# A change to a kernel

A Trainium2 kernel in raw Bass. Each change is traced through the code before it is run; then its result is given, and at the end why.

## The inputs

From the reference program:

~~~python
kernel_name = 'mk_gnn_resnorm_d4_gnn_r64_3ea19b'
~~~

The reference program's inputs, by name, type and shape:

~~~text
x: float32 [100000, 64]
src: int32 [50000]
dst: int32 [50000]
edge_attr_16: float32 [50000, 16]
L0_gnn_W: float32 [64, 64]
L0_gnn_c: float32 [1]
L1_gnn_W1_1: float32 [64, 64]
L1_gnn_W2_1: float32 [64, 64]
L1_gnn_W1_2: float32 [64, 64]
L1_gnn_W2_2: float32 [64, 64]
L2_gnn_W: float32 [64, 256]
L2_gnn_att_src: float32 [1, 4, 64]
L2_gnn_att_dst: float32 [1, 4, 64]
L2_gnn_bias: float32 [64]
L3_gnn_W: float32 [64, 64]
L3_gnn_a: float32 [144, 1]
~~~

## The kernel

This version passes the check below. Parts that the changes do not touch are left out, as marked.

~~~python
import itertools
import math
from contextlib import ExitStack
import concourse.bass as bass
from concourse import mybir
F32 = mybir.dt.float32
I32 = mybir.dt.int32
BF16 = mybir.dt.bfloat16
F16 = mybir.dt.float16
ALU = mybir.AluOpType
ACT = mybir.ActivationFunctionType
AX = mybir.AxisListType
P = 128
D = 64
# ... lines 15 to 41 left out
EPS, CLIP, LN_EPS, SLOPE = 1e-15, 0.98, 1e-5, 0.2
# ... lines 43 to 62 left out
class Engine:
    def __init__(self, sem, names):
        self.sem, self.names, self.next = sem, names.split(), 0
# ... lines 66 to 183 left out
def set_up(nc, g, w, sem):
    ctx = ExitStack()
    with ctx:
# ... lines 187 to 207 left out
        with nc.Block() as block:
            @block.gpsimd
            def _(gp):
# ... lines 211 to 214 left out
                gp.memset(g.eps[:, :], EPS)
# ... lines 216 to 231 left out
            def _(sp):
# ... lines 233 to 237 left out
                for a in range(2):
                    half = slice(a * D, (a + 1) * D)
                    load(w0[half, :], w.L0_W[:, :])
                    load(w3[half, :], w.L3_W[:, :])
                    load(w_att[half, :, :], w.L2_W.rearrange("k (h d) -> k h d", h=HEADS))
                    for q in range(2):
                        load(g.w_heads[half, q, :], w.L2_W[:, (2 * q + a) * D:(2 * q + a + 1) * D])
                    load(w1[half, :], w.L1_W1_1[:, :])
                    load(w12[half, :], w.L1_W1_2[:, :])
                    load(g.w_conv1[half, :], (w.L1_W1_1, w.L1_W2_1)[a][:, :])
                    load(g.w_conv2[half, :], (w.L1_W1_2, w.L1_W2_2)[a][:, :])
                for a, x in enumerate((w.L2_att_dst, w.L2_att_src)):
                    load(att[:, a, :, :].rearrange("p h d -> p (h d)"), x.rearrange("a h d -> a (h d)").to_broadcast([P, HEADS * D]))
                load(a3[:, 0, :], w.L3_a[D:2 * D, :].rearrange("k a -> a k").to_broadcast([P, D]))
                load(a3[:, 1, :], w.L3_a[0:D, :].rearrange("k a -> a k").to_broadcast([P, D]))
                load(g.bias[:, :], w.L2_bias.rearrange("(a d) -> a d", a=1).to_broadcast([P, D]))
                load(g.c_cols[:, 0:1], w.L0_c.rearrange("(a d) -> a d", a=1).to_broadcast([P, 1]))
                assert n == w.loads, n
            @block.tensor
            def _(pe):
                pe.wait_ge(const, 2)
                pe.wait_ge(loaded, 16 * w.loads)
                pe.matmul(colsum[:, :], lhsT=ones[:, :], rhs=w0[0:D, :], start=True, stop=True).then_inc(pe_done, 1)
            @block.vector
            def _(v):
                n = 0
                def step(instruction):
                    nonlocal n
                    n += 1
                    instruction.then_inc(dve, 1)
                    v.wait_ge(dve, n)
                v.wait_ge(loaded, 16 * w.loads)
                v.wait_ge(const, 2)
                v.wait_ge(pe_done, 1)
                v.tensor_copy(g.k_row[:, :], colsum[:, :])
                step(v.tensor_copy(prod0[:, 1, :], w0[:, :]))
                step(v.tensor_tensor(prod0[:, 0, :], w0[:, :], g.k_row[:, :], ALU.mult))
                step(v.tensor_reduce(sum0[:, :], prod0[:, :, :], AX.X, ALU.add))
                for a in range(2):
                    half = slice(a * D, (a + 1) * D)
                    v.tensor_copy(g.w0_pair[half, a, 0:D], w0[half, :])
                    v.tensor_copy(g.w00_pair[half, a, :], w0[half, :])
                    v.tensor_copy(g.w0_pair[half, a, D:D + 2], sum0[half, :])
                    v.memset(g.w0_pair[half, a, D + 2:], 1.0)
                step(v.tensor_reduce(g.k_cols[:, 0:1], g.k_row[:, :], AX.X, ALU.add))
                step(v.tensor_tensor(prod0[:, 0, :], g.k_row[:, :], g.k_row[:, :], ALU.mult))
                step(v.tensor_reduce(g.k_cols[:, 1:2], prod0[:, 0, :], AX.X, ALU.add))
                step(v.tensor_scalar(g.k_cols[:, 0:1], g.k_cols[:, 0:1], EPS, None, ALU.mult))
                step(v.tensor_scalar(g.k_cols[:, 1:2], g.k_cols[:, 1:2], EPS * EPS, None, ALU.mult))
                step(v.tensor_tensor(prod[:, :, :, :].rearrange("p a h d -> p a (h d)"), att[:, :, :, :].rearrange("p a h d -> p a (h d)"),
                                     w_att[:, :, :].rearrange("p h d -> p (h d)").unsqueeze(1).to_broadcast([P, 2, HEADS * D]), ALU.mult))
                step(v.tensor_reduce(summed[:, :, :], prod[:, :, :, :], AX.X, ALU.add))
                step(v.tensor_reduce(mean[:, :], w_att[:, :, :].rearrange("p h d -> p d h"), AX.X, ALU.add))
                step(v.tensor_scalar(mean[:, :], mean[:, :], 1.0 / HEADS, None, ALU.mult))
                step(v.tensor_scalar(g.w_heads[:, :, :], g.w_heads[:, :, :], 1.0 / HEADS, None, ALU.mult))
                for i, rows in enumerate((mean[:, :], g.bias[:, :], w3[:, :], g.w_conv2[:, :], g.w_heads[:, 0, :], g.w_heads[:, 1, :], w12[:, :])):
                    step(v.tensor_reduce(row_means[:, i:i + 1], rows, AX.X, ALU.add))
                step(v.tensor_scalar(row_means[:, :], row_means[:, :], 1.0 / D, None, ALU.mult))
                for i, (centred, rows) in enumerate(((mean[:, :], mean[:, :]), (g.bias[:, :], g.bias[:, :]), (w3_centred[:, :], w3[:, :]),
                                                     (g.w_conv2[:, :], g.w_conv2[:, :]), (g.w_heads[:, 0, :], g.w_heads[:, 0, :]),
                                                     (g.w_heads[:, 1, :], g.w_heads[:, 1, :]), (w12[:, :], w12[:, :]))):
                    step(v.tensor_scalar(centred, rows, row_means[:, i:i + 1], None, ALU.subtract))
                step(v.tensor_tensor(prod3[:, :, :], a3[:, :, :], w3[:, :].unsqueeze(1).to_broadcast([P, 2, D]), ALU.mult))
                step(v.tensor_reduce(sum3[:, :], prod3[:, :, :], AX.X, ALU.add))
                for a in range(2):
                    half = slice(a * D, (a + 1) * D)
                    v.tensor_copy(g.w2_pair[half, a, 0:8], summed[half, :, :].rearrange("p a h -> p (a h)"))
                    v.tensor_copy(g.w2_pair[half, a, 8:], mean[half, :])
                    v.tensor_copy(g.a3_pair[half, a, :], sum3[half, :])
                    v.tensor_copy(g.w3_pair[half, a, :], w3_centred[half, :])
                    v.tensor_copy(g.w1_pair[half, a, :], w1[half, :])
                    v.tensor_copy(g.w12_pair[half, a, :], w12[half, :])
                c = g.cs
                v.wait_ge(pooled, 1)
                step(v.reciprocal(c["1/sqrt"], c["sqrt"]))
                step(v.tensor_scalar(c["clip"], c["1/sqrt"], CLIP, None, ALU.mult))
                step(v.tensor_scalar(c["-2c"], c["c"], -2.0, None, ALU.mult))
                step(v.tensor_tensor(c["c*c"], c["c"], c["c"], ALU.mult))
    sem.clear()
def factors(nc, g, sem):
# ... lines 318 to 324 stand in the diff
            A[x] = node[x][:, :, :].rearrange("p c j -> p (c j)")
        for i, x in enumerate(("yk", "sy", "sf")):
            A[x] = g.tails[:, :, :, i].rearrange("p c j -> p (c j)")
        to_act, from_act, dve = sem("fa_to_act"), sem("fa_from_act"), sem("fa_dve")
        asked = []
        with nc.Block() as block:
            @block.vector
            def _(v):
                n = 0
                def step(instruction):
                    nonlocal n
                    n += 1
                    instruction.then_inc(dve, 1)
                    v.wait_ge(dve, n)
                def ts(out, x, a, op, b=None, op2=None):
                    if op2 is None:
                        step(v.tensor_scalar(A[out], A[x], a, None, op))
                    else:
                        step(v.tensor_scalar(A[out], A[x], a, b, op, op2))
                def tt(out, x, y, op):
                    step(v.tensor_tensor(A[out], A[x], A[y], op))
                def stt(out, x, a, y, op, op2):
# ... lines 347 to 415 stand in the diff
                tt("t", "sg", "yn", ALU.mult)
                tt("nh2", "t", "t", ALU.mult)
# ... lines 418 to 431 stand in the diff
            def _(a):
                for i, (out, x, f, scale, bias) in enumerate(asked):
                    a.wait_ge(to_act, i + 1)
                    a.activation(A[out], A[x], f, bias=bias, scale=c["sqrt"] if scale == "sqrt" else scale).then_inc(from_act, 1)
    sem.clear()
def place(nc, g, x, sem):
    ctx = ExitStack()
    with ctx:
        def sb(label, shape, dt=F32):
            return ctx.enter_context(nc.sbuf_tensor(f"pl_{label}", shape, dt))
        xin, row, x1 = sb("x", [P, 4, GROUP, D]), sb("row", [P, 4, GROUP, D + 4]), sb("x1", [P, 4, GROUP, D + 1])
        centred, squares, small = sb("centred", [P, 4, GROUP, D]), sb("squares", [P, 2, GROUP, D]), sb("small", [P, 4, 4, GROUP])
        loaded, stored, x1_stored = (sem.quad(f"pl_{q}") for q in ("loaded", "stored", "x1_stored"))
        ones = sem("pl_ones")
        shifted, spread = Engine(sem("pl_shifted"), "shift centre"), Engine(sem("pl_spread"), "sum var inverse")
        tailed, squared, rooted, scaled = (Engine(sem(f"pl_{q}"), q) for q in ("tails", "squares", "root", "x1"))
        def per_node(name, n):
            return g.node[name][:, bass.ds(n, 1), :].rearrange("p a j -> p j a")
        def per(a):
            return a.unsqueeze(2).to_broadcast([P, GROUP, D])
        with nc.Block() as block:
            @block.sync
            def _(sp):
                def body(c0, c1, c2):
                    if c0:
                        h = c0.slot
                        if not (isinstance(c0.n, int) and c0.n < 4):
                            sp.wait_ge(shifted.sem, shifted.after(c0.n - 4, "centre"))
                            sp.nop(nofuse=True)
                        if isinstance(c0.n, int) and c0.n == CH - 1:
                            sp.dma_start(flat(xin[0:TAIL, h, :, :]), x[(CH - 1) * NODES:N, :]
                                         .rearrange("(p j) k -> p (j k)", j=GROUP)).then_inc(loaded[h], 16)
                        else:
                            sp.dma_start(flat(xin[:, h, :, :]), chunk_rows(x, c0.n, D)).then_inc(loaded[h], 16)
                    if c2:
                        sp.wait_ge(shifted.sem, shifted.after(c2.n, "shift"))
                        sp.nop(nofuse=True)
                        sp.wait_ge(tailed.sem, tailed.after(c2.n, "tails"))
                        sp.nop(nofuse=True)
                        sp.dma_start(chunk_rows(g.T0, c2.n, D + 4), flat(row[:, c2.slot, :, :])).then_inc(stored[c2.slot], 16)
                stages(sp, CH, 4, 2, body, tail=1)
                for h in range(4):
                    sp.wait_ge(stored[h], len(range(h, CH, 4)) * 16)
            @block.scalar
            def _(a):
                def body(c0, c1, c2, c3):
                    if c2:
                        n, h = c2.n, c2.slot
                        a.wait_ge(spread.sem, spread.after(n, "inverse"))
                        rooted.done(a.activation(small[:, h, 3, :], small[:, h, 2, :], ACT.Sqrt), "root")
                    if c1:
                        n, h, b = c1.n, c1.slot, c1.slot % 2
                        a.wait_ge(stored[h], c1.k * 16)
                        for i, name in enumerate(("nh2", "s1", "zs", "ez")):
                            last = a.activation(row[:, h, :, D + i:D + i + 1], per_node(name, n), ACT.Copy)
                        tailed.done(last, "tails")
                        a.wait_ge(shifted.sem, shifted.after(n, "centre"))
                        if not (isinstance(n, int) and n < 2):
                            a.wait_ge(spread.sem, spread.after(n - 2, "sum"))
                        squared.done(a.activation(squares[:, b, :, :], centred[:, h, :, :], ACT.Square), "squares")
                    if c3:
                        n, h = c3.n, c3.slot
                        a.wait_ge(ones, 1)
                        a.wait_ge(scaled.sem, scaled.after(n, "x1"))
                        a.dma_start(chunk_rows(g.X1, n, D + 1), flat(x1[:, h, :, :])).then_inc(x1_stored[h], 16)
                stages(a, CH, 4, 3, body)
                for h in range(4):
                    a.wait_ge(x1_stored[h], len(range(h, CH, 4)) * 16)
            @block.vector
            def _(v):
                v.memset(x1[:, :, :, D:], 1.0).then_inc(ones, 1)
                def body(c0, c1, c2, c3):
                    if c1:
                        n, h = c1.n, c1.slot
                        v.wait_ge(loaded[h], (c1.k + 1) * 16)
                        v.wait_ge(stored[h], c1.k * 16)
                        shifted.done(v.tensor_tensor(row[:, h, :, 0:D], xin[:, h, :, :], per_node("shift", n).to_broadcast([P, GROUP, D]), ALU.add), "shift")
                        if not (isinstance(n, int) and n < 4):
                            v.wait_ge(scaled.sem, scaled.after(n - 4, "x1"))
                        shifted.done(v.tensor_tensor(centred[:, h, :, :], xin[:, h, :, :], per_node("centre", n).to_broadcast([P, GROUP, D]), ALU.add), "centre")
# ... lines 512 to 519 left out
                    if c3:
                        n, h = c3.n, c3.slot
                        v.wait_ge(rooted.sem, rooted.after(n, "root"))
# ... lines 523 to 545 left out
def sort_edges(nc, g, src, dst, l3_a, attr, x, sem):
# ... lines 547 to 549 left out
    with whole:
        words = whole.enter_context(nc.sbuf_tensor("sort_words", [P, ORDERS, 3, COLS], F32))
        ctx = ExitStack()
        with ctx:
# ... lines 554 to 580 left out
            turn_act, turn_pe = Engine(sem("pr_act"), "xt n2"), Engine(sem("pr_pe"), "turn")
# ... lines 582 to 592 left out
            with nc.Block() as block:
                @block.sync
                def _(sp):
# ... lines 596 to 604 left out
                    def body(c0):
                        if c0:
                            h = c0.slot
                            if not (isinstance(c0.n, int) and c0.n < 4):
                                sp.wait_ge(turn_act.sem, turn_act.after(c0.n - 4, "n2"))
# ... lines 610 to 741 left out
                def _(a):
# ... lines 743 to 747 left out
                    for n in range(CH + 1):
                        for k in turn_at(n):
                            land(k)
                        if n < CH:
# ... lines 752 to 755 left out
                            turn_act.done(a.activation(xt[:, b, :, :].rearrange("p q m -> p (q m)"), x_turned[:, :],
                                                       ACT.Identity, bias=g.eps[:, :]), "xt")
                            a.wait_ge(x_loaded[h], (n // 4 + 1) * 16)
                            if n >= 2:
                                a.wait_ge(turn_act.sem, turn_act.after(n - 2, "n2"))
                            for j in range(GROUP):
                                last = a.activation(squares[:, 0, b, j, :], xin[:, h, j, :], ACT.Square, bias=g.eps[:, :],
                                                    accum_out=g.node["n2"][:, n, j:j + 1])
                            turn_act.done(last, "n2")
# ... lines 765 to 778 left out
def attend_edges(nc, g, name, s, kind, others, target, sem):
# ... lines 780 to 789 left out
    with ctx:
# ... lines 791 to 858 left out
        with nc.Block() as block:
# ... lines 860 to 953 left out
            def _(v):
# ... lines 955 to 960 left out
                def body(*c):
                    gather, attending, adding, end = c[0], c[1], c[2], c[3]
                    if kind == "heads" and c[5]:
                        norm(c[5], J)
# ... lines 965 to 1003 left out
                def loop_logs(c, count):
# ... lines 1005 to 1026 left out
                    logs_dve.done(v.tensor_tensor(logs[:, b, 0, 0:count], tops, most, ALU.subtract), "r0")
                    logs_dve.done(v.tensor_tensor(logs[:, b, 1, 0:count], q[1], most, ALU.subtract), "r1")
# ... lines 1029 to 1050 left out
                def norm(c, count):
# ... lines 1052 to 1120 left out
                def weigh(c):
# ... lines 1122 to 1125 left out
                    dve.done(v.tensor_tensor(lows[:, b, 0, :, :], top[:, h, 0:J, :], top[:, h, 1:, :], ALU.subtract), "fall")
# ... lines 1127 to 1129 left out
                    dve.done(v.tensor_tensor(lows[:, b, 1, :, :], score[:, b, :, :], top[:, h, 1:, :], ALU.subtract), "rise")
# ... lines 1131 to 1176 left out
                def rises_of(c):
# ... lines 1178 to 1186 left out
                    end_dve.done(v.tensor_tensor(fin[:, 0, :, :], tops, most[:, 0, :, :], ALU.subtract), "f1")
                    end_dve.done(v.tensor_tensor(fin[:, 1, :, :], own_loop, most[:, 0, :, :], ALU.subtract), "f2")
# ... lines 1189 to 1247 left out
                v.tensor_tensor(fix[:, 2, :], head[:, TOP:], fix[:, 1, :], ALU.subtract)
                fix_dve.done(v.tensor_tensor(rises[:, :, :], rises[:, :, :], fix[:, 1, :].unsqueeze(2).to_broadcast([P, H, P]), ALU.subtract), "less")
# ... lines 1250 to 1269 left out
                if kind == "heads":
# ... lines 1271 to 1283 left out
                    norm(c, 1)
# ... lines 1285 to 1292 left out
            def _(a):
# ... lines 1294 to 1329 left out
                def loop_products(c, count):
                    n, h = c.n, c.slot
                    a.wait_ge(end_dve.sem, end_dve.after(n, "alpha"))
                    for j in range(count):
                        for q in range(H):
                            last = a.activation(z[:, 1, j, q * D:(q + 1) * D], mine[:, h, j, 8:], ACT.Copy, scale=share[:, 1, j, q:q + 1])
# ... lines 1336 to 1349 left out
                def roots(c, count):
# ... lines 1351 to 1354 left out
                    rooted.done(a.activation(small[:, 3, 0:count], small[:, 2, 0:count], ACT.Sqrt))
# ... lines 1356 to 1454 left out
    def after(self, n, q=0):
# ... lines 1456 to 1467 left out
def attend_edges0(nc, g, sem):
# ... lines 1469 to 1472 left out
    with ctx:
# ... lines 1474 to 1502 left out
        dve = Engine(sem(f"{name}_dve"), "prod dot ss dots a c1 c2 nn den rden f1 f2 t1 t2 ma rn2 rd rr low clip lndiff score keep top fall fallen rise")
        act = Engine(sem(f"{name}_act"), "square root ln1 ln2 ex")
# ... lines 1505 to 1507 left out
        ball_act = Engine(sem(f"{name}_ball_act"), "low exp above z sq root tanh")
        centre = Engine(sem(f"{name}_centre"), "total centre spread var inverse")
# ... lines 1510 to 1517 left out
        with nc.Block() as block:
# ... lines 1519 to 1560 left out
            def _(v):
# ... lines 1562 to 1602 left out
                def products(c):
# ... lines 1604 to 1635 left out
                    dve.done(v.tensor_tensor(big[:, 1, :, :], other_y[b][:, :, :], per(tmp[:, 10, :]), ALU.mult), "t2")
                    need("t2")
# ... lines 1638 to 1651 left out
                def clipped(c):
                    v.wait_ge(act.sem, act.after(c.n, "root"))
                    dve.done(v.tensor_scalar(tmp[:, 16, :], tmp[:, 15, :], CLIP, None, ALU.min), "clip")
                def distances(c):
# ... lines 1656 to 1659 left out
                    dve.done(v.tensor_tensor(tmp[:, 19, :], tmp[:, 18, :], tmp[:, 17, :], ALU.subtract), "lndiff")
                    need(dve, "lndiff")
                    dve.done(v.tensor_scalar(score[:, b, :], tmp[:, 19, :], cs["1/sqrt"], None, ALU.mult), "score")
# ... lines 1663 to 1667 left out
                    dve.done(v.tensor_tensor(lows[:, b, 0, :], top[:, h, 0:J], top[:, h, 1:], ALU.subtract), "fall")
                    need(dve, "fall")
                    dve.done(v.tensor_tensor(lows[:, b, 0, :], lows[:, b, 0, :], pen, ALU.min), "fallen")
                    dve.done(v.tensor_tensor(lows[:, b, 1, :], score[:, b, :], top[:, h, 1:], ALU.subtract), "rise")
# ... lines 1672 to 1706 left out
                def shares(c, count):
# ... lines 1708 to 1722 left out
                    share.done(v.tensor_scalar(q[:, 2, :], q[:, 1, :], cs["sqrt"], None, ALU.mult), "rc")
# ... lines 1724 to 1738 left out
                def factor(c, count):
# ... lines 1740 to 1743 left out
                    v.wait_ge(ball_act.sem, ball_act.after(n, "root"))
                    ball.done(v.tensor_scalar(q[:, 2, :], q[:, 1, :], cs["clip"], None, ALU.max), "zm")
# ... lines 1746 to 1748 left out
                    ball.done(v.tensor_scalar(q[:, 4, :], q[:, 3, :], cs["clip"], None, ALU.mult), "zf")
# ... lines 1750 to 1755 left out
                def on_ball(c, count):
# ... lines 1757 to 1764 left out
                    ball.done(v.tensor_scalar(q[:, 10, :], q[:, 9, :], cs["1/sqrt"], None, ALU.mult), "s3")
# ... lines 1766 to 1773 left out
                def centred(c, count):
# ... lines 1775 to 1779 left out
                    centre.done(v.tensor_reduce(q[:, 0, :], rows, AX.X, ALU.add), "total")
                    v.wait_ge(centre.sem, centre.after(n, "total"))
                    centre.done(v.scalar_tensor_tensor(out=rows, in0=per(q[:, 0, :], count), scalar=-1.0 / D, in1=rows, op0=ALU.mult, op1=ALU.add), "centre")
                def variances(c, count):
                    n, b = c.n, c.slot % 2
                    q = norm_t[:, b, :, 0:count]
                    def need(step):
                        v.wait_ge(centre.sem, centre.after(n, step))
                    v.wait_ge(y_squared.sem, y_squared.after(n))
                    centre.done(v.tensor_reduce(q[:, 1, :], y_squares[:, 0:count, :], AX.X, ALU.add), "spread")
                    need("spread")
                    centre.done(v.tensor_scalar(q[:, 2, :], q[:, 1, :], 1.0 / D, LN_EPS, ALU.mult, ALU.add), "var")
                    need("var")
                    centre.done(v.reciprocal(q[:, 3, :], q[:, 2, :]), "inverse")
                def x1_rows(c, count):
# ... lines 1795 to 1801 left out
                    v.wait_ge(centre.sem, centre.after(n, "centre"))
# ... lines 1803 to 1818 left out
                v.tensor_tensor(fix[:, 2:3], head[:, TOP:], fix[:, 1:2], ALU.subtract)
                fix_dve.done(v.tensor_tensor(rises[:, :], rises[:, :], fix[:, 1:2].to_broadcast([P, P]), ALU.subtract), "less")
# ... lines 1821 to 1841 left out
            def _(a):
                a.wait_ge(set_up, 1)
                def body(*c):
# ... lines 1845 to 1862 left out
                    if c[2]:
                        n = c[2].n
                        a.wait_ge(dve.sem, dve.after(n, "low"))
                        act.done(a.activation(tmp[:, 15, :], tmp[:, 14, :], ACT.Sqrt), "root")
                        a.wait_ge(dve.sem, dve.after(n, "clip"))
                        act.done(a.activation(tmp[:, 17, :], tmp[:, 16, :], ACT.Ln, bias=1.0, scale=1.0), "ln1")
                        act.done(a.activation(tmp[:, 18, :], tmp[:, 16, :], ACT.Ln, bias=1.0, scale=-1.0), "ln2")
# ... lines 1870 to 1901 left out
                def exponents(c, count):
# ... lines 1903 to 1909 left out
                    ball_act.done(a.activation(low[:, 0:count, :], att[:, 0:count, :], ACT.Relu, scale=-1.0), "low")
                    need("low")
                    ball_act.done(a.activation(exps[:, 0:count, :], low[:, 0:count, :], ACT.Exp, scale=-1.0), "exp")
                    ball_act.done(a.activation(above[:, 0:count, :], att[:, 0:count, :], ACT.Relu), "above")
                def z_rows(c, count):
# ... lines 1915 to 1918 left out
                    ball_act.done(a.activation(z[:, 0:count, :], elu[:, 0:count, :], ACT.Identity, bias=g.eps[:, :]), "z")
                    a.wait_ge(ball_act.sem, ball_act.after(n, "z"))
                    ball_act.done(a.activation(z_squares[:, 0:count, :], z[:, 0:count, :], ACT.Square), "sq")
                def z_root(c, count):
                    a.wait_ge(ball.sem, ball.after(c.n, "z2"))
                    ball_act.done(a.activation(ball_t[:, 1, 0:count], ball_t[:, 0, 0:count], ACT.Sqrt), "root")
                def z_tanh(c, count):
                    a.wait_ge(ball.sem, ball.after(c.n, "zn"))
                    ball_act.done(a.activation(ball_t[:, 7, 0:count], ball_t[:, 5, 0:count], ACT.Tanh, scale=cs["sqrt"]), "tanh")
                def y_squares_of(c, count):
                    n, b = c.n, c.slot % 2
                    a.wait_ge(centre.sem, centre.after(n, "centre"))
                    if begun(c, 1):
                        a.wait_ge(centre.sem, centre.after(n - 1, "spread"))
                    y_squared.done(a.activation(y_squares[:, 0:count, :], y[:, b, 0:count, :], ACT.Square))
                def roots(c, count):
# ... lines 1935 to 1937 left out
                    rooted.done(a.activation(row[:, h, 0:count, D:], small[:, h, 4, 0:count].unsqueeze(2), ACT.Sqrt), "rso")
                    a.wait_ge(centre.sem, centre.after(n, "inverse"))
                    rooted.done(a.activation(norm_t[:, b, 4, 0:count], norm_t[:, b, 3, 0:count], ACT.Sqrt), "rstd")
# ... lines 1941 to 1988 left out
def convolve_edges1(nc, g, sem):
    name, s, W, RING, SKEW = "e1", 1, D + 1, 4, 4
    ctx = ExitStack()
    with ctx:
# ... lines 1993 to 2025 left out
        root, x_copied, h_slot, g2_made = (Step(sem(f"{name}_{q}")) for q in ("root", "x_copied", "h_slot", "g2_made"))
        evac, slot_turned, slot_product = Step(sem(f"{name}_evac"), 8), Step(sem(f"{name}_slot_turned"), 2), Step(sem(f"{name}_slot_product"))
        t1, m1, t2, m2, t3, m3 = (Step(sem(f"{name}_{q}"), 2) for q in ("t1", "m1", "t2", "m2", "t3", "m3"))
# ... lines 2029 to 2033 left out
        with nc.Block() as block:
# ... lines 2035 to 2128 left out
            def _(v):
# ... lines 2130 to 2183 left out
                def degrees(c, count):
                    n, h, b = c.n, c.slot, c.slot % 2
                    if begun(c, 2):
                        v.wait_ge(root.sem, root.after(n - 2))
# ... lines 2188 to 2190 left out
                def both_parts(c, count):
# ... lines 2192 to 2194 left out
                    v.wait_ge(root.sem, root.after(n))
# ... lines 2196 to 2254 left out
                def node_bias(c):
# ... lines 2256 to 2258 left out
                    b2_done.done(v.tensor_tensor(rows, rows, g.bias[:, :].unsqueeze(1).to_broadcast([P, 2 * GROUP, D]), ALU.add))
# ... lines 2260 to 2280 left out
            def _(a):
# ... lines 2282 to 2287 left out
                def body(*c):
                    c0, c1, c2, c3, c4 = c
                    if c3:
# ... lines 2291 to 2294 left out
                        n_root.done(a.activation(small[:, 3, :, :], small[:, 2, :, :], ACT.Sqrt))
# ... lines 2296 to 2301 left out
                    for chunk, turn, product, tile in ((c2, t2, m2, h1_t), (c4, t3, m3, x2_t), (c1, t1, m1, x1_t)):
# ... lines 2303 to 2334 left out
                def relu_rows(c, q):
                    n, b = c.n, c.slot % 2
                    a.wait_ge(m1.sem, m1.after(n, q))
                    if q == 0 and begun(c, 2):
                        a.wait_ge(g2_done.sem, g2_done.after(n - 2))
                        a.wait_ge(t2.sem, t2.after(n - 2, 1))
                    relu.done(a.activation(h1[:, b, q, :, :], h1_of[:, :, :], ACT.Relu))
                def degree_roots(c, count):
                    n, b = c.n, c.slot % 2
                    a.wait_ge(slot_degree.sem, slot_degree.after(n, "inverse"))
                    root.done(a.activation(g.rsi[:, bass.ds(n * J, count)], degree[:, b, 1, 0:count], ACT.Sqrt))
# ... lines 2346 to 2373 left out
            def _(t):
# ... lines 2375 to 2377 left out
                def body(*c):
                    c0, c1, c2, c3, c4 = c
                    n = round_of(c)
                    for q in range(2):
                        if c2:
                            t.wait_ge(relu.sem, relu.after(c2.n, q))
                            free(n, q)
                            turn_pairs(t2, q, h1[:, c2.slot % 2, q, :, :])
# ... lines 2386 to 2453 left out
def convolve_edges2(nc, g, sem):
    name, s, RING, SKEW = "e2", 1, 4, 6
    ctx = ExitStack()
    with ctx:
# ... lines 2458 to 2491 left out
        with nc.Block() as block:
# ... lines 2493 to 2567 left out
            def _(v):
# ... lines 2569 to 2573 left out
                def body(*c):
                    if c[4]:
                        norm(c[4], J)
# ... lines 2577 to 2637 left out
                def norm(c, count):
# ... lines 2639 to 2663 left out
                def closing(c, count):
# ... lines 2665 to 2678 left out
                    close.done(v.tensor_tensor(b2[:, h, :, :], b2[:, h, :, :], g.bias[:, :].unsqueeze(1).to_broadcast([P, J, D]), ALU.add), "b2")
# ... lines 2680 to 2721 left out
                norm(FIX, 1)
# ... lines 2723 to 2731 left out
            def _(a):
# ... lines 2733 to 2739 left out
                def body(*c):
                    if c[4]:
                        roots(c[4], J)
                    if c[2]:
# ... lines 2744 to 2747 left out
                        n_rooted.done(a.activation(n_small[:, 3, :, :], n_small[:, 2, :, :], ACT.Sqrt))
# ... lines 2749 to 2783 left out
                def roots(c, count):
# ... lines 2785 to 2788 left out
                    rooted.done(a.activation(small[:, 3, 0:count], small[:, 2, 0:count], ACT.Sqrt))
# ... lines 2790 to 2890 left out
def own_scores(nc, g, name, s, own, heads, sem):
    ctx = ExitStack()
    with ctx:
# ... lines 2894 to 2899 left out
        with nc.Block() as block:
            @block.vector
            def _(v):
# ... lines 2903 to 2915 left out
                steps.done(v.tensor_tensor(ends[:, :, :], own[:, 0:T, :], ends[:, :, :], ALU.subtract), "ends")
# ... lines 2917 to 2928 left out
def finish_edges(nc, g, out_rows, sem):
# ... lines 2930 to 2932 left out
    with ctx:
# ... lines 2934 to 2977 left out
        with nc.Block() as block:
# ... lines 2979 to 3057 left out
            def _(v):
# ... lines 3059 to 3063 left out
                def body(ahead, *c):
                    if c[5]:
                        norm(c[5], J)
# ... lines 3067 to 3110 left out
                def weigh(c):
# ... lines 3112 to 3117 left out
                    dve.done(v.tensor_tensor(lows[:, 0, :], top[:, h, 0:J], top[:, h, 1:], ALU.subtract), "fall")
                    need("fall")
                    dve.done(v.tensor_tensor(lows[:, 0, :], lows[:, 0, :], g.pen[s][:, bass.ds(n * J, J)], ALU.min), "fallen")
                    dve.done(v.tensor_tensor(lows[:, 1, :], score[:, :], top[:, h, 1:], ALU.subtract), "rise")
# ... lines 3122 to 3145 left out
                def close_logs(c, count):
# ... lines 3147 to 3154 left out
                    logs_dve.done(v.tensor_tensor(logs[:, 0, 0:count], sum_tops, most, ALU.subtract), "r0")
                    logs_dve.done(v.tensor_tensor(logs[:, 1, 0:count], tops, most, ALU.subtract), "r1")
# ... lines 3157 to 3189 left out
                def norm(c, count):
# ... lines 3191 to 3201 left out
                def out_slots(c, count):
                    n, h, b = c.n, c.slot, c.slot % 2
                    v.wait_ge(rooted.sem, rooted.after(n))
                    scale = small[:, 3, 0:count].unsqueeze(2).to_broadcast([P, count, D])
                    if count == J:
                        v.wait_ge(out_kept[h], c.k * 16)
                        out_made.done(v.tensor_tensor(out[:, h, :, :], y[:, b, :, :], scale, ALU.mult))
                    else:
                        v.tensor_tensor(fixed[:, 0:D].unsqueeze(1), y[:, b, 0:1, :], scale, ALU.mult).then_inc(set_up, 1)
# ... lines 3211 to 3260 left out
                v.tensor_tensor(fix[:, 2:3], head[:, D + 1:], fix[:, 1:2], ALU.subtract)
                fix_dve.done(v.tensor_scalar(rises[:, :], rises[:, :], fix[:, 1:2], None, ALU.subtract), "less")
# ... lines 3263 to 3273 left out
                norm(FIX, 1)
# ... lines 3275 to 3282 left out
            def _(a):
                def body(*c):
                    if c[5]:
                        roots(c[5], J)
                    if c[4]:
# ... lines 3288 to 3291 left out
                        n_rooted.done(a.activation(n_small[:, 3, :], n_small[:, 2, :], ACT.Sqrt))
# ... lines 3293 to 3343 left out
                def roots(c, count):
# ... lines 3345 to 3348 left out
                    rooted.done(a.activation(small[:, 3, 0:count], small[:, 2, 0:count], ACT.Sqrt))
# ... lines 3350 to 3418 left out
def gnn_kernel(nc, x, src, dst, edge_attr_16, L0_gnn_W, L0_gnn_c, L1_gnn_W1_1, L1_gnn_W2_1, L1_gnn_W1_2,
# ... lines 3420 to 3438 left out
    with ctx:
# ... lines 3440 to 3454 left out
        g.bias, g.k_row, g.k_cols = sb("bias", [P, D]), sb("k_row", [P, D]), sb("k_cols", [P, 2])
        g.c_cols, g.eps = sb("c_cols", [P, 8]), sb("eps", [P, 1])
        g.cs = {q: g.c_cols[:, i:i + 1] for i, q in enumerate(("c", "sqrt", "1/sqrt", "clip", "-2c", "c*c"))}
# ... lines 3458 to 3463 left out
        g.node = {q: of_nodes.enter_context(nc.sbuf_tensor(f"node_{q}", [P, CH, GROUP], F32)) for q in
                  "n2 y2 nh2 s1 zs ez shift centre".split()}
# ... lines 3466 to 3496 left out
~~~

## The check

Each version is built for the chip and then run in the instruction-level simulator with its race detector on. The run must end, and the outputs must be finite and agree with the reference within bounds. A version can fail by a data race, a semaphore race, a deadlock, NaN or inf, wrong values, a read of memory that it has not written, or a refusal by the build. The simulator fills memory that was never written with NaN and refuses most reads of bytes that still belong to an earlier tile.

## Change 1, to the kernel above

~~~diff
--- before.py
+++ after.py
@@ -318,7 +318,7 @@
     ctx = ExitStack()
     with ctx:
         node, c = g.node, g.cs
-        names = "n fs zeta a pn pc yn sp b t t2 m u s sg".split()
+        names = "n fs zeta a pn pc yn sp b t t2 m u s sg ln0 ln1".split()
         tile = {x: ctx.enter_context(nc.sbuf_tensor(f"fa_{x}", [P, CH * GROUP], F32)) for x in names}
         A = {x: tile[x][:, :] for x in names}
         for x in ("n2", "y2", "nh2", "s1", "zs", "ez", "shift", "centre"):
@@ -347,69 +347,65 @@
                     step(v.scalar_tensor_tensor(out=A[out], in0=A[x], scalar=a, in1=A[y], op0=op, op1=op2))
                 def inv(out, x):
                     step(v.reciprocal(A[out], A[x]))
-                def on_act(out, x, f, scale=1.0, bias=0.0):
+                def ask(out, x, f, scale=1.0, bias=0.0):
                     asked.append((out, x, f, scale, bias))
                     v.sem_inc(to_act, 1)
+                def on_act(out, x, f, scale=1.0, bias=0.0):
+                    ask(out, x, f, scale, bias)
                     v.wait_ge(from_act, len(asked))
-                def clip_factor(out, norm, limit):
-                    ts("t", norm, limit, ALU.max)
-                    inv("t", "t")
-                    ts(out, "t", limit, ALU.mult)
+                def root(out, x):
+                    on_act(out, x, ACT.Sqrt)
                 def artanh(out, x):
+                    ask("ln0", x, ACT.Ln, 1.0, 1.0)
+                    ask("ln1", x, ACT.Ln, -1.0, 1.0)
                     tt("t", x, x, ALU.mult)
                     ts("t2", "t", 1 / 15, ALU.mult, 1 / 13, ALU.add)
                     for d in (11, 9, 7, 5, 3, 1):
                         tt("t2", "t2", "t", ALU.mult)
                         ts("t2", "t2", 1 / d, ALU.add)
                     tt("t2", "t2", x, ALU.mult)
-                    on_act("t", x, ACT.Ln, 1.0, 1.0)
-                    on_act("u", x, ACT.Ln, -1.0, 1.0)
-                    tt("t", "t", "u", ALU.subtract)
-                    ts("t", "t", 0.5, ALU.mult)
                     ts("m", x, 0.25, ALU.is_lt)
                     tt("t2", "t2", "m", ALU.mult)
-                    ts("m", x, 0.25, ALU.is_ge)
+                    ts("m", x, 0.25, ALU.is_ge, 0.5, ALU.mult)
+                    v.wait_ge(from_act, len(asked))
+                    tt("t", "ln0", "ln1", ALU.subtract)
                     tt("t", "t", "m", ALU.mult)
                     tt(out, "t", "t2", ALU.add)
-                on_act("n", "n2", ACT.Sqrt)
-                clip_factor("fs", "n", CLIP)
-                tt("n", "n", "fs", ALU.mult)
+                root("n", "n2")
+                ts("fs", "n", CLIP, ALU.min)
+                ask("a", "fs", ACT.Tanh)
                 inv("s", "n")
-                on_act("n", "n", ACT.Tanh)
-                tt("a", "n", "s", ALU.mult)
-                tt("a", "a", "fs", ALU.mult)
+                ts("centre", "sf", -1.0 / D, ALU.mult, EPS, ALU.add)
+                v.wait_ge(from_act, len(asked))
+                tt("a", "a", "s", ALU.mult)
                 inv("s", "a")
                 ts("shift", "s", EPS, ALU.mult, EPS, ALU.add)
-                ts("centre", "sf", -1.0 / D, ALU.mult, EPS, ALU.add)
                 tt("s", "a", "a", ALU.mult)
                 tt("t", "s", "n2", ALU.mult)
                 tt("u", "a", "sf", ALU.mult)
                 stt("t", "u", 2 * EPS, "t", ALU.mult, ALU.add)
-                ts("t", "t", D * EPS * EPS, ALU.add, 0.0, ALU.max)
-                on_act("pn", "t", ACT.Sqrt)
-                clip_factor("pc", "pn", CLIP)
-                tt("pn", "pn", "pc", ALU.mult)
+                ts("pc", "t", D * EPS * EPS, ALU.add, 0.0, ALU.max)
+                ask("pn", "pc", ACT.Sqrt)
                 tt("t", "s", "y2", ALU.mult)
                 tt("u", "a", "yk", ALU.mult)
                 stt("t", "u", 2 * EPS, "t", ALU.mult, ALU.add)
                 ts("t", "t", g.k_cols[:, 1:2], ALU.add)
                 ts("t", "t", 0.0, ALU.max)
-                on_act("yn", "t", ACT.Sqrt)
-                tt("sp", "a", "sy", ALU.mult)
-                ts("sp", "sp", g.k_cols[:, 0:1], ALU.add)
-                ts("s", "pn", c["sqrt"], ALU.mult, 0.9, ALU.min)
+                root("yn", "t")
+                ts("s", "pn", CLIP, ALU.min)
+                ts("s", "s", c["sqrt"], ALU.mult, 0.9, ALU.min)
                 artanh("b", "s")
                 inv("s", "pn")
                 tt("b", "b", "s", ALU.mult)
-                tt("b", "b", "pc", ALU.mult)
                 ts("b", "b", c["1/sqrt"], ALU.mult)
                 tt("n", "b", "yn", ALU.mult)
-                clip_factor("fs", "n", c["clip"])
-                tt("n", "n", "fs", ALU.mult)
+                ts("fs", "n", c["clip"], ALU.min)
+                ask("fs", "fs", ACT.Tanh, "sqrt")
                 inv("s", "n")
-                on_act("n", "n", ACT.Tanh, "sqrt")
-                tt("n", "n", "s", ALU.mult)
-                tt("n", "n", "fs", ALU.mult)
+                tt("sp", "a", "sy", ALU.mult)
+                ts("sp", "sp", g.k_cols[:, 0:1], ALU.add)
+                v.wait_ge(from_act, len(asked))
+                tt("n", "fs", "s", ALU.mult)
                 tt("n", "n", "b", ALU.mult)
                 ts("sg", "n", c["1/sqrt"], ALU.mult)
                 tt("s1", "sg", "a", ALU.mult)
@@ -418,14 +414,12 @@
                 tt("u", "sg", "sp", ALU.mult)
                 stt("t", "u", 2 * EPS, "nh2", ALU.mult, ALU.add)
                 ts("t", "t", D * EPS * EPS, ALU.add, 0.0, ALU.max)
-                on_act("n", "t", ACT.Sqrt)
-                clip_factor("fs", "n", CLIP)
-                tt("n", "n", "fs", ALU.mult)
-                ts("s", "n", c["sqrt"], ALU.mult, 0.9, ALU.min)
+                root("n", "t")
+                ts("s", "n", CLIP, ALU.min)
+                ts("s", "s", c["sqrt"], ALU.mult, 0.9, ALU.min)
                 artanh("b", "s")
                 inv("s", "n")
-                tt("b", "b", "s", ALU.mult)
-                tt("zeta", "b", "fs", ALU.mult)
+                tt("zeta", "b", "s", ALU.mult)
                 tt("zs", "zeta", "s1", ALU.mult)
                 ts("ez", "zeta", EPS, ALU.mult)
             @block.scalar
~~~

### Trace

1. The diff, in order.
   - `names` gains `ln0` and `ln1`: two `[P, CH * GROUP]` F32 SBUF tiles.
   - `on_act` splits into `ask` (append, `v.sem_inc(to_act, 1)`) and a wait. `clip_factor` goes and `root` is added.
   - `artanh` asks for both Ln before the series and waits later. The 0.5 moves into mask `m`.
   - First block: `n`, `fs`, `a`, `s` rewritten, Tanh goes into `a`, `centre` moves under it.
   - `pn`/`pc`: Sqrt from `pc` into `pn` without an immediate wait. `yn` uses `root`.
   - `sp` moves under the second Tanh, which runs in place in `fs`.
   - Last block: `n`, `s`, `b`, `zeta` without `fs`.

2. Names. The removed `clip_factor` had four callers: `fs` from `n`, `pc` from `pn`, `fs` with `c["clip"]`, and the last `fs`. Each is deleted in the diff, and the unchanged lines between the hunks call only `tt`. `root` and `ask` are defined before use. The scalar block runs `for i, (out, x, f, scale, bias) in enumerate(asked)`, and `ask` appends tuples in that same order. Nothing dangles.

3. The semaphores by count. The requests are numbered: 1 Sqrt n; 2 Tanh a; 3 Sqrt pn; 4 Sqrt yn; 5, 6 Ln; 7 Tanh fs; 8 Sqrt n; 9, 10 Ln. ScalarE waits `a.wait_ge(to_act, i + 1)`, and each activation adds one to `from_act`.
   The vector waits are `from_act` at 1, 2, 4, 6, 7, 8 and 10. Request 3 has no wait of its own, and the wait for 4 covers it.
   Could a wait be met by a different increment? Each wait asks for every increment requested so far, so no later activation can supply the count. Could ScalarE wait for ever? The vector queue issues all requests counted in each wait before that wait. Totals agree at 10 and 10.

4. Does `sem_inc`, which is no datapath operation, fire before a producing vector write lands? Every datapath operation in this block goes through `step`, with `instruction.then_inc(dve, 1)` followed by `v.wait_ge(dve, n)`. The producer has therefore completed before the increment is reached. For request 5, the last writer of `s` is the second `ts("s", "s", c["sqrt"], ...)`, which is stepped. The PSUM page of the Trainium skill warns that a trailing sequencer increment is no completion signal; here the `dve` wait supplies completion.

5. Request 2 in flight: ScalarE reads `fs` and writes `a`. The vector engine runs `inv("s", "n")` and `ts("centre", "sf", ...)`, touching `n`, `s`, `sf` and `centre`. None is `fs` or `a`. `v.wait_ge(from_act, len(asked))` asks for 2 before `tt("a", "a", "s", ALU.mult)`. `a` has no earlier reader. Disjoint and closed.

6. Request 3 in flight: ScalarE reads `pc` and writes `pn`. The vector engine writes `t` and `u`, reading `s`, `y2`, `a`, `yk` and `k_cols`. The old code asked the square root from `t`, which the next line overwrites. Does the new one still read `t`? No: `ts("pc", "t", D * EPS * EPS, ALU.add, 0.0, ALU.max)` puts the input in `pc`, not touched again. The first use of `pn` is `ts("s", "pn", CLIP, ALU.min)`, after `root("yn", "t")` waited for 4. The value of `s` in `tt("t", "s", "y2", ...)` is still `a*a`.

7. Requests 5 and 6 in flight: ScalarE reads `s` twice and writes `ln0` and `ln1`. The vector series reads `s` and writes `t`, `t2` and `m` only. Shared reads are harmless. The wait for 6 precedes `tt("t", "ln0", "ln1", ALU.subtract)`, so both tiles have been written before their first read. `s` is overwritten by `inv("s", "pn")` only after that wait.
   On the second call, request 9 writes `ln0` anew. The old reader is the stepped subtraction, far before the ninth `sem_inc`, so write-after-read is ordered through `to_act`.

8. Request 7 in flight: `ask("fs", "fs", ACT.Tanh, "sqrt")`. ScalarE reads and writes `fs`; the vector engine does `inv("s", "n")` and the two `sp` lines, reading `n`, `a`, `sy` and `k_cols`. The wait for 7 precedes `tt("n", "fs", "s", ALU.mult)`. Does moving `sp` lose its input? `a` is not written after its first block, and `sp` is first read at `tt("u", "sg", "sp", ...)`, later. Closed.

9. Algebra, with L = CLIP. Old `fs` = L/max(n, L), so the clipped norm is min(n, L).
   - First: old a = tanh(min)/min × fs. Since fs = min/n, this is tanh(min)/n, which the new lines compute. With n = 8: old 0.753/0.98 × 0.1225 = 0.0941; new 0.753/8 = 0.0941.
   - `b`: old artanh/min(pn) × pc equals artanh/pn. The 0.9 bound still applies after `c["sqrt"]`.
   - `n`: old tanh(sqrt·min)/min × fs equals the new tanh/n; the limit is `c["clip"]` = CLIP/sqrt, and min with it is the same clip.
   - `zeta`: artanh over the unclipped n, the same reduction.
   Roundings change by a few units only.

10. The mask: old (ln0 − ln1) × 0.5 × [x ≥ 0.25]; new (ln0 − ln1) × (0.5 × [x ≥ 0.25]). The `ts` argument order `(out, x, a, op, b, op2)` makes is_ge the first operation and mult the second. At x = 0.9 the logs are of 1.9 and 0.1, finite, so the zero mask times the log yields no NaN. Small x goes by the series as before.
   Does dropping the clip bring a new zero divisor? min(n, CLIP) is zero exactly when n is, so no reciprocal becomes infinite that was finite.

11. Operands. Vector scalars are immediates or `[P, 1]` SBUF columns already used as such, and min takes the same `c["clip"]` that max took. Ln keeps bias 1.0 and scales ±1.0. All tiles are F32 in SBUF over all partitions. The two added tiles join fourteen of the same size; `CH` and `GROUP` are in lines left out, so no total can be formed. The growth is one seventh of this stage's `fa_` tiles, released with its context.

12. Weighing: no fault was found in ordering, counts or values. The riskiest new access is ScalarE writing `pn` from `pc` with no wait of its own, closed by the wait for 4 inside `root("yn", "t")`. The remaining doubt is the unseen space total. The forecast is a pass.

Verdict before the run: it passes the check (chance of passing: 95 in 100).

### Result

The version passed the check. It also gave the right result on a Trainium2 chip.

## Why change 1 passed

A near version failed with a data race:

~~~text
RaceCondition: Single-core race (core 0)
WRITE(fa_s) without proper synchronization with prior op READ(fa_s) which is Activation instruction #1948, but this WRITE is only synchronized with Activation instructions through #1947.
Prior Instruction I-7493 : ACT Activation wait:S[fa_to_act]>=2 out=[dt.float32@fa_a_set:[[784, 128], [1, 784]]] in=[dt.float32@fa_s_set:[[784, 128], [1, 784]], 0, 1, 0] func=ActivationFunctionType.Tanh  update:S[fa_from_act]++1
Current Instruction I-7310 : DVE Reciprocal out=[dt.float32@fa_s_set:[[784, 128], [1, 784]]] in=[dt.float32@fa_n_set:[[784, 128], [1, 784]]]  update:S[fa_dve]++1
~~~

From that version to this one:

~~~diff
--- before.py
+++ after.py
@@ -373,6 +373,6 @@
                     tt(out, "t", "t2", ALU.add)
                 root("n", "n2")
-                ts("s", "n", CLIP, ALU.min)
-                ask("a", "s", ACT.Tanh)
+                ts("fs", "n", CLIP, ALU.min)
+                ask("a", "fs", ACT.Tanh)
                 inv("s", "n")
                 ts("centre", "sf", -1.0 / D, ALU.mult, EPS, ALU.add)
~~~

The likeliest place to break is the first Tanh, which is now asked for and left in flight. `ask("a", "fs", ACT.Tanh)` only raises `to_act`. The vector queue then goes straight on to `inv("s", "n")`, with no `from_act` wait until after the `centre` line. The code's rule is that, between an `ask` and the next `v.wait_ge(from_act, len(asked))`, the vector engine may not write what ScalarE reads, nor touch what it writes.

The line that keeps this is `ts("fs", "n", CLIP, ALU.min)`: the Tanh reads `fs`, and the reciprocal writes `s`.

The near version put the clipped norm in `s` and asked `ask("a", "s", ACT.Tanh)`. Its message names that pair: the ACT Activation reads `fa_s` for Tanh under `fa_to_act>=2`, the second request. The DVE Reciprocal writes `fa_s`, synchronized with Activation instructions only through #1947, not #1948. The step semaphore `dve` orders vector work alone, so it could not order that write after the read.

The other asks keep to the rule too: Sqrt reads `pc`, the two Ln read `s` while the series writes `t`, `t2` and `m`, and the second Tanh works in place in `fs`.

The trace in hindsight. The forecast was right. Step 5 decided it: it set ScalarE's `fs` and `a` against the vector engine's `n`, `s`, `sf` and `centre`, the pair on which the near version failed. Steps 6 to 8 close the other open requests in the same way.

Step 11 is false in "join fourteen of the same size": the old `names` string holds fifteen. "one seventh of this stage's `fa_` tiles" should therefore be two fifteenths. The message gives 784 F32 columns a tile, so the growth is 6272 bytes per partition. The space total rested on lines left out; the accepted build settles that doubt. The result also settles that the rewritten clip algebra stays within bounds.

To carry over. When a blocking request to another engine is split into an ask and a later wait, list each buffer that the request reads and writes, and check every instruction moved or left between the two, above all scratch tiles rewritten there.
